# Start-up and first-blocks schedule of sequence 0: load order and pacing, engine warm-up, layer-norm split, projection and retention interleave

A Trainium2 kernel in raw Bass for eight cores, reviewed for correctness before it was run.

## The reference

~~~python
import numpy as np
import jax
import jax.numpy as jnp
def _softmax(x, axis=-1):
    return jax.nn.softmax(x, axis=axis)
def _gelu(x):
    return jax.nn.gelu(x, approximate=True)
def _silu(x):
    return jax.nn.silu(x)
def _sigmoid(x):
    return jax.nn.sigmoid(x)
def _layernorm(x, axis=-1, eps=1e-5):
    m = jnp.mean(x, axis=axis, keepdims=True)
    v = jnp.var(x, axis=axis, keepdims=True)
    return (x - m) / jnp.sqrt(v + eps)
def _scatter_add(tgt, idx, src, axis=0):
    return tgt.at[idx].add(src)
def _segment_sum(src, seg, n):
    return jax.ops.segment_sum(src, seg, n)
kernel_name = 'mk_recurrent_d1_jaxref_1024_1e9bef'
def setup_inputs(seed: int = 0):
    np.random.seed(seed)
    _w = jnp.asarray
    def _L0_attn_setup():
        import jax, jax.numpy as jnp
        import numpy as np
        D_MODEL = 1024
        NUM_HEADS = 4
        KEY_DIM = 1024
        VALUE_DIM = 2048
        HEAD_QK = KEY_DIM // NUM_HEADS
        HEAD_V = VALUE_DIM // NUM_HEADS
        EPS = 1e-05
        CHUNK = 64
        ROPE_BASE = 10000.0
        def apply_rotary(q, k):
            n, d = (q.shape[1], q.shape[-1])
            inv_freq = 1.0 / ROPE_BASE ** (jnp.arange(0, d, 2, dtype=jnp.float32) / d)
            t = jnp.arange(n, dtype=jnp.float32)
            freqs = jnp.outer(t, inv_freq)
            cos = jnp.cos(freqs)[None, :, None, :]
            sin = jnp.sin(freqs)[None, :, None, :]
            def rot(x):
                x1, x2 = jnp.split(x, 2, axis=-1)
                return jnp.concatenate([x1 * cos - x2 * sin, x2 * cos + x1 * sin], axis=-1)
            return (rot(q), rot(k))
        def chunk_retention(q, k, v, gamma, chunk=CHUNK):
            B, H, N, dk = q.shape
            dv = v.shape[-1]
            NC = N // chunk
            qc = jnp.moveaxis(q.reshape(B, H, NC, chunk, dk), 2, 0)
            kc = jnp.moveaxis(k.reshape(B, H, NC, chunk, dk), 2, 0)
            vc = jnp.moveaxis(v.reshape(B, H, NC, chunk, dv), 2, 0)
            idx = jnp.arange(chunk)
            rel = idx[:, None] - idx[None, :]
            D = jnp.where(rel >= 0, gamma[:, None, None] ** rel, 0.0)
            cross_q = (gamma[:, None] ** (idx + 1))[None, :, :, None]
            cross_k = (gamma[:, None] ** (chunk - 1 - idx))[None, :, :, None]
            gC = (gamma ** chunk)[None, :, None, None]
            def step(S, qkv):
                qb, kb, vb = qkv
                attn = jnp.einsum('bhid,bhjd->bhij', qb, kb) * D[None]
                o_intra = jnp.einsum('bhij,bhjd->bhid', attn, vb)
                o_inter = jnp.einsum('bhid,bhde->bhie', qb * cross_q, S)
                S_new = gC * S + jnp.einsum('bhjd,bhje->bhde', kb * cross_k, vb)
                return (S_new, o_intra + o_inter)
            S0 = jnp.zeros((B, H, dk, dv), dtype=q.dtype)
            _, o = jax.lax.scan(step, S0, (qc, kc, vc))
            return jnp.moveaxis(o, 0, 2).reshape(B, H, N, dv)
        def rmsnorm(x, w):
            var = jnp.mean(x * x, axis=-1, keepdims=True)
            return x * jax.lax.rsqrt(var + EPS) * w
        key = jax.random.key(seed)
        ks = jax.random.split(key, 7)
        B, N = (2, 4096)
        s = 0.02
        return {'x': jax.random.normal(ks[0], (B, N, D_MODEL), dtype=jnp.float32), 'Wq': jax.random.normal(ks[1], (D_MODEL, D_MODEL), dtype=jnp.float32) * s, 'Wk': jax.random.normal(ks[2], (D_MODEL, D_MODEL), dtype=jnp.float32) * s, 'Wv': jax.random.normal(ks[3], (D_MODEL, VALUE_DIM), dtype=jnp.float32) * s, 'Wg': jax.random.normal(ks[4], (D_MODEL, VALUE_DIM), dtype=jnp.float32) * s, 'Wo': jax.random.normal(ks[5], (VALUE_DIM, D_MODEL), dtype=jnp.float32) * s, 'gn_weight': jnp.ones((HEAD_V,), dtype=jnp.float32)}
    _L0_attn_in = _L0_attn_setup()
    def _L0_ffn_setup():
        import jax, jax.numpy as jnp
        import numpy as np
        DIM = 1024
        HIDDEN = 3072
        SCALE = 1.0 / 127.0
        def _dequant(w_int, dtype):
            return w_int.astype(dtype) * jnp.asarray(SCALE, dtype)
        key = jax.random.key(seed)
        k_x, k_g, k_u, k_d = jax.random.split(key, 4)
        x = jax.random.normal(k_x, (4, 2048, DIM), dtype=jnp.float32)
        w_gate = jax.random.randint(k_g, (HIDDEN, DIM), -127, 128, dtype=jnp.int32)
        w_up = jax.random.randint(k_u, (HIDDEN, DIM), -127, 128, dtype=jnp.int32)
        w_down = jax.random.randint(k_d, (DIM, HIDDEN), -127, 128, dtype=jnp.int32)
        return {'x': x, 'w_gate': w_gate, 'w_up': w_up, 'w_down': w_down}
    _L0_ffn_in = _L0_ffn_setup()
    _d = {
        "L0_attn_x": _L0_attn_in["x"],
        "L0_attn_Wq": _L0_attn_in["Wq"],
        "L0_attn_Wk": _L0_attn_in["Wk"],
        "L0_attn_Wv": _L0_attn_in["Wv"],
        "L0_attn_Wg": _L0_attn_in["Wg"],
        "L0_attn_Wo": _L0_attn_in["Wo"],
        "L0_attn_gn_weight": _L0_attn_in["gn_weight"],
        "L0_ffn_w_gate": _L0_ffn_in["w_gate"],
        "L0_ffn_w_up": _L0_ffn_in["w_up"],
        "L0_ffn_w_down": _L0_ffn_in["w_down"],
    }
    _x0 = _d["L0_attn_x"]
    _d["L0_attn_x"] = jax.random.normal(jax.random.fold_in(jax.random.key(seed), 1), (16, 2048, 1024), dtype=_x0.dtype)
    del _x0
    return _d
def reference(L0_attn_x, L0_attn_Wq, L0_attn_Wk, L0_attn_Wv, L0_attn_Wg, L0_attn_Wo, L0_attn_gn_weight, L0_ffn_w_gate, L0_ffn_w_up, L0_ffn_w_down):
    def _L0_attn_ref(x, Wq, Wk, Wv, Wg, Wo, gn_weight):
        import jax, jax.numpy as jnp
        import numpy as np
        D_MODEL = 1024
        NUM_HEADS = 4
        KEY_DIM = 1024
        VALUE_DIM = 2048
        HEAD_QK = KEY_DIM // NUM_HEADS
        HEAD_V = VALUE_DIM // NUM_HEADS
        EPS = 1e-05
        CHUNK = 64
        ROPE_BASE = 10000.0
        def apply_rotary(q, k):
            n, d = (q.shape[1], q.shape[-1])
            inv_freq = 1.0 / ROPE_BASE ** (jnp.arange(0, d, 2, dtype=jnp.float32) / d)
            t = jnp.arange(n, dtype=jnp.float32)
            freqs = jnp.outer(t, inv_freq)
            cos = jnp.cos(freqs)[None, :, None, :]
            sin = jnp.sin(freqs)[None, :, None, :]
            def rot(x):
                x1, x2 = jnp.split(x, 2, axis=-1)
                return jnp.concatenate([x1 * cos - x2 * sin, x2 * cos + x1 * sin], axis=-1)
            return (rot(q), rot(k))
        def chunk_retention(q, k, v, gamma, chunk=CHUNK):
            B, H, N, dk = q.shape
            dv = v.shape[-1]
            NC = N // chunk
            qc = jnp.moveaxis(q.reshape(B, H, NC, chunk, dk), 2, 0)
            kc = jnp.moveaxis(k.reshape(B, H, NC, chunk, dk), 2, 0)
            vc = jnp.moveaxis(v.reshape(B, H, NC, chunk, dv), 2, 0)
            idx = jnp.arange(chunk)
            rel = idx[:, None] - idx[None, :]
            D = jnp.where(rel >= 0, gamma[:, None, None] ** rel, 0.0)
            cross_q = (gamma[:, None] ** (idx + 1))[None, :, :, None]
            cross_k = (gamma[:, None] ** (chunk - 1 - idx))[None, :, :, None]
            gC = (gamma ** chunk)[None, :, None, None]
            def step(S, qkv):
                qb, kb, vb = qkv
                attn = jnp.einsum('bhid,bhjd->bhij', qb, kb) * D[None]
                o_intra = jnp.einsum('bhij,bhjd->bhid', attn, vb)
                o_inter = jnp.einsum('bhid,bhde->bhie', qb * cross_q, S)
                S_new = gC * S + jnp.einsum('bhjd,bhje->bhde', kb * cross_k, vb)
                return (S_new, o_intra + o_inter)
            S0 = jnp.zeros((B, H, dk, dv), dtype=q.dtype)
            _, o = jax.lax.scan(step, S0, (qc, kc, vc))
            return jnp.moveaxis(o, 0, 2).reshape(B, H, N, dv)
        def rmsnorm(x, w):
            var = jnp.mean(x * x, axis=-1, keepdims=True)
            return x * jax.lax.rsqrt(var + EPS) * w
        B, N, _ = x.shape
        H = NUM_HEADS
        q1 = (x @ Wq).reshape(B, N, H, HEAD_QK)
        k1 = (x @ Wk).reshape(B, N, H, HEAD_QK)
        q1, k1 = apply_rotary(q1, k1)
        q = jnp.transpose(q1, (0, 2, 1, 3)) * HEAD_QK ** (-0.5)
        k = jnp.transpose(k1, (0, 2, 1, 3))
        v = jnp.transpose((x @ Wv).reshape(B, N, H, HEAD_V), (0, 2, 1, 3))
        gamma = 1.0 - jnp.exp2(-5.0 - jnp.arange(H, dtype=jnp.float32))
        o = chunk_retention(q, k, v, gamma)
        o = jnp.transpose(o, (0, 2, 1, 3))
        o = rmsnorm(o, gn_weight)
        g = jax.nn.silu(x @ Wg)
        o = o.reshape(B, N, VALUE_DIM) * g
        return o @ Wo
    def _L0_ffn_ref(x, w_gate, w_up, w_down):
        import jax, jax.numpy as jnp
        import numpy as np
        DIM = 1024
        HIDDEN = 3072
        SCALE = 1.0 / 127.0
        def _dequant(w_int, dtype):
            return w_int.astype(dtype) * jnp.asarray(SCALE, dtype)
        wg = _dequant(w_gate, x.dtype)
        wu = _dequant(w_up, x.dtype)
        wd = _dequant(w_down, x.dtype)
        gate = jnp.einsum('bsd,hd->bsh', x, wg)
        up = jnp.einsum('bsd,hd->bsh', x, wu)
        h = jax.nn.silu(gate) * up
        return jnp.einsum('bsh,dh->bsd', h, wd)
    x = L0_attn_x
    xn = _layernorm(x, axis=-1)
    s = _L0_attn_ref(xn, L0_attn_Wq, L0_attn_Wk, L0_attn_Wv, L0_attn_Wg, L0_attn_Wo, L0_attn_gn_weight)
    g = _silu(_L0_ffn_ref(xn, L0_ffn_w_gate, L0_ffn_w_up, L0_ffn_w_down))
    x = x + s * g
    return x
~~~

## The kernel before

This version passed the check below.

~~~python
import numpy as np
import ml_dtypes
import concourse.bass as bass
import concourse.mybir as mybir
from concourse.bass_utils import run_bass_kernel_spmd
BF = ml_dtypes.bfloat16
F32 = mybir.dt.float32
BF16 = mybir.dt.bfloat16
I32 = mybir.dt.int32
AF = mybir.ActivationFunctionType
ALU = mybir.AluOpType
NCORE = 8
SEQ = 2
T = 2048
D = 1024
H = 4
DV = 512
KC = D // 128
HID = 3072
HM = HID // 128
NB = 4
NCH = 16
EPS = 1e-5
Q127 = 1.0 / 127.0
SQRT2 = 1.4142135623730951
MAGIC = float(0x5F3759DF)
GAMMAS = [1.0 - 2.0 ** (-5.0 - h) for h in range(H)]
GC = [g ** 128 for g in GAMMAS]
class Sem:
    def __init__(self, nc, name):
        self.h = nc.alloc_semaphore(name)
        self.n = 0
class Lane:
    def __init__(self):
        self.q = []
        self.seen = {}
    def wait(self, *toks):
        for tok in toks:
            if tok is None:
                continue
            sem, v = tok
            if v <= 0 or self.seen.get(sem, 0) >= v:
                continue
            self.seen[sem] = v
            self.q.append((None, sem, v))
    def do(self, fn, sem=None, k=1):
        self.q.append((fn, sem, k))
        if sem is None:
            return None
        sem.n += k
        return (sem, sem.n)
    def replay(self, eng):
        for fn, sem, k in self.q:
            if fn is None:
                eng.wait_ge(sem.h, k)
            else:
                ins = fn(eng)
                if sem is not None:
                    ins.then_inc(sem.h, k)
def _host_consts():
    f = np.arange(128, dtype=np.float64)
    inv_freq = 1.0 / (10000.0 ** (2.0 * f / 256.0))
    ang = np.outer(inv_freq, np.arange(T, dtype=np.float64))
    cosb = np.cos(ang).astype(BF)
    sinb = np.sin(ang).astype(BF)
    j = np.arange(128)
    idm = np.zeros((128, 256), dtype=np.float64)
    idm[:, 0:128] = np.eye(128)
    idm[:, 128:256] = (j[None, :] >= j[:, None])
    sml = np.zeros((128, 8), dtype=np.float64)
    for h in range(H):
        sml[:, h] = GAMMAS[h] ** (127.0 - j)
        c = GAMMAS[h] ** (j + 1.0) / 16.0
        sml[:, 4 + h] = 1024.0 * EPS / (c * c)
    return cosb, sinb, idm.astype(BF), sml.astype(np.float32)
def build_nc():
    nc = bass.Bass("TRN2", target_bir_lowering=False)
    DT = nc.dram_tensor
    x_d = DT("x", [SEQ * T, D], F32, kind="ExternalInput")
    wq_d = DT("wq", [H, 128, 2048], F32, kind="ExternalInput")
    wk_d = DT("wk", [H, 128, 2048], F32, kind="ExternalInput")
    wv_d = DT("wv", [H, 128, 4096], F32, kind="ExternalInput")
    wg_d = DT("wgt", [H, 128, 4096], F32, kind="ExternalInput")
    wo_d = DT("wo", [128, 16 * D], F32, kind="ExternalInput")
    gn_d = DT("gn", [128, 4], F32, kind="ExternalInput")
    fgw_d = DT("fgw", [HM, 128, D], I32, kind="ExternalInput")
    fuw_d = DT("fuw", [HM, 128, D], I32, kind="ExternalInput")
    fdw_d = DT("fdw", [128, HM * D], I32, kind="ExternalInput")
    cos_d = DT("cosb", [128, T], BF16, kind="ExternalInput")
    sin_d = DT("sinb", [128, T], BF16, kind="ExternalInput")
    idm_d = DT("idm", [128, 256], BF16, kind="ExternalInput")
    sml_d = DT("sml", [128, 8], F32, kind="ExternalInput")
    wgu_bf = DT("wgu_bf", [HM, 128, 2048], BF16, kind="Internal")
    og_sp = DT("og_sp", [SEQ * NCH, 128, 2048], BF16, kind="Internal")
    out_d = DT("out", [SEQ * T, D], F32, kind="ExternalOutput")
    base = (nc.sbuf_base + 31) // 32 * 32
    room = (nc.sbuf_usable_end - base) // 32 * 32
    nc.alloc_sbuf_tensor("arena", [128, room // 2], BF16)
    pos = [base]
    def at(name, cols, dt, offset):
        return nc.alloc_sbuf_tensor_at(name, [128, cols], dt, offset=offset)
    def take(nbytes):
        o = pos[0]
        pos[0] += (nbytes + 31) // 32 * 32
        assert pos[0] <= base + room, (pos[0], base + room)
        return o
    def new(name, cols, dt):
        return at(name, cols, dt, take(cols * (4 if dt == F32 else 2)))
    cos_sb = new("cos_sb", T, BF16)
    sin_sb = new("sin_sb", T, BF16)
    idm_sb = new("idm_sb", 256, BF16)
    sml_sb = new("sml_sb", 8, F32)
    gn_sb = new("gn_sb", 4, F32)
    ss_sb = new("ss_sb", 4, F32)
    st_sb = new("st_sb", 2 * 12, F32)
    mv_sb = new("mv_sb", 2 * 2, F32)
    nl_sb = new("nl_sb", 2 * 4, F32)
    nr_sb = new("nr_sb", 4 * 4, F32)
    xnT = new("xnT", KC * T, BF16)
    o_wo = take(32768)
    wo_sb = at("wo_sb", 16 * D, BF16, o_wo)
    xa = at("xa", 8 * D, F32, o_wo)
    r1 = take(24576)
    wgu = at("wgu", 6 * 2048, BF16, r1)
    r2 = take(49152)
    wd_sb = at("wd_sb", HM * D, BF16, r2)
    WB = []
    for nm, o in (("A", r1), ("B", r2), ("C", r2 + 24576)):
        WB.append((at("wq" + nm, 2048, BF16, o), at("wk" + nm, 2048, BF16, o + 4096),
                   at("wv" + nm, 4096, BF16, o + 8192), at("wg" + nm, 4096, BF16, o + 16384)))
    r3 = take(24576)
    hT = at("hT", HM * 512, BF16, r3)
    BL = []
    for i in range(2):
        o = r3 + 12288 * i
        BL.append((at(f"qT{i}", 1024, BF16, o), at(f"kT{i}", 1024, BF16, o + 2048),
                   at(f"vt{i}", 2048, BF16, o + 4096), at(f"gg{i}", 2048, BF16, o + 8192)))
    z1 = take(8192)
    ogl = at("ogl", 2 * 2048, BF16, z1)
    Sb = [at("S0", 1024, BF16, z1), at("S1", 1024, BF16, z1 + 2048)]
    eraw = at("eraw", 2 * 1024, BF16, z1 + 4096)
    z2 = take(8192)
    ropeA = at("ropeA", 1024, BF16, z2)
    ropeB = at("ropeB", 1024, BF16, z2 + 2048)
    og = at("og", 4 * 512, BF16, z2 + 4096)
    z3 = take(4096)
    ktok = at("ktok", 2 * 1024, BF16, z3)
    ox = [at("ox0", D, F32, z3), at("ox1", D, F32, z2), at("ox2", D, F32, z2 + 4096)]
    z4 = take(4096)
    g2 = at("g2", D, F32, z4)
    atm = at("atm", 2 * 128, BF16, z4)
    dump = at("dump", 512, BF16, z4 + 512)
    st0 = at("st0", 4 * 12, F32, z4 + 1536)
    mv0 = at("mv0", 4 * 2, F32, z4 + 1536 + 256)
    nl0 = at("nl0", 20, F32, z4 + 1536 + 320)
    sg = new("sg", 3 * 512, BF16)
    xl = new("xl", 2 * D, F32)
    xn = new("xn", 2 * D, BF16)
    ring = [nc.alloc_psum_tensor(f"R{i}", [128, 512], F32) for i in range(4)]
    OA = nc.alloc_psum_tensor("OA", [128, 1024], F32)
    U = nc.alloc_psum_tensor("U", [128, 1024], F32)
    S = {n: Sem(nc, n) for n in (
        "pe act dve poolc const gn wo0 "
        "xl0 xl1 xa0 xa1 xa2 xa3 xa4 xa5 xa6 xa7 ox0 ox1 ox2 st0 st1 st2 "
        "ogs0 ogs1 ogs2 ogs3 kt0 kt1 xt0 xt1 xt2 xt3 ogl0 ogl1 cs0 cs1 cs2 cs3 "
        "wgu0 wgu1 wgu2 wgu3 wgu4 wgu5 wdb wdc pc0 pc1 pc2 pc3 "
        "wqA wkA wvA wgA wqB wkB wvB wgB wqC wkC wvC wgC").split()}
    PE, ACT, DVE, POOL, SP = Lane(), Lane(), Lane(), Lane(), Lane()
    sPE, sACT, sDVE, sPC = S["pe"], S["act"], S["dve"], S["poolc"]
    def dma(lane, sem, out, in_):
        return lane.do(lambda e: e.dma_start(out=out, in_=in_), sem, 16)
    def dma_t(sem, out, in_):
        return SP.do(lambda e: e.dma_start_transpose(out=out, in_=in_), sem, 16)
    ring_free = [None] * 4
    ring_i = [0]
    free = {"U": None, ("O", 0): None, ("O", 1): None}
    g2_free = [None]
    w_tok = {}
    w_use = [None] * 3
    xn_tok = {}
    xl_tok, xl_free = [None] * 2, [None] * 2
    xn_free = [None] * 2
    blk_free = [dict(q=None, k=None, v=None, g=None) for _ in range(2)]
    rope_tok, v_tok, g_tok = {}, {}, {}
    rope_last = [None]
    ox_tok, ox_free = [None] * 3, [None] * 3
    kt_tok, kt_free = {}, [None] * 2
    eraw_free = [None] * 2
    t_const = [None]
    gn_tok = [None]
    def consts():
        for o_, i_ in ((idm_sb, idm_d), (sml_sb, sml_d)):
            t_const[0] = dma(SP, S["const"], o_[:, :], i_[:, :])
    def gn_load():
        gn_tok[0] = dma(SP, S["gn"], gn_sb[:, :], gn_d[:, :])
    cs_tok = [None] * NB
    def cs_load(n):
        for o_, i_ in ((cos_sb, cos_d), (sin_sb, sin_d)):
            cs_tok[n] = dma(SP, S[f"cs{n}"], o_[:, n * 512:(n + 1) * 512], i_[:, n * 512:(n + 1) * 512])
    def rsqrt16(lane, sem, tok, v, y, a, z):
        lane.wait(tok)
        t = lane.do(lambda e: e.tensor_scalar(out=y.bitcast(I32), in0=v.bitcast(I32), scalar1=-0.5,
                                              scalar2=MAGIC, op0=ALU.mult, op1=ALU.add), sem)
        for p, q, c in ((y, z, -3.0), (z, y, -12.0)):
            lane.wait(t)
            t = lane.do(lambda e, p=p: e.tensor_scalar(out=a, in0=p, scalar1=p, scalar2=v,
                                                       op0=ALU.mult, op1=ALU.mult), sem)
            lane.wait(t)
            t = lane.do(lambda e, p=p, q=q, c=c: e.tensor_scalar(out=q, in0=a, scalar1=c, scalar2=p,
                                                                 op0=ALU.add, op1=ALU.mult), sem)
        return t
    def ln_load(s, t):
        b = t % 2
        SP.wait(xl_free[b])
        row = s * T + t * 128
        xl_tok[b] = dma(SP, S[f"xl{b}"], xl[:, b * D:(b + 1) * D], x_d[row:row + 128, :])
    def ln_norm(s, t):
        b = t % 2
        xs = xl[:, b * D:(b + 1) * D]
        DVE.wait(xl_tok[b])
        DVE.do(lambda e: e.bn_stats(out=st_sb[:, b * 12:b * 12 + 6], in_=xs[:, 0:512]))
        t0 = DVE.do(lambda e: e.bn_stats(out=st_sb[:, b * 12 + 6:b * 12 + 12], in_=xs[:, 512:1024]), sDVE)
        DVE.wait(t0)
        t1 = DVE.do(lambda e: e.bn_aggr(out=mv_sb[:, b * 2:b * 2 + 2], in_=st_sb[:, b * 12:b * 12 + 12]), sDVE)
        DVE.wait(t1)
        v_ = nl_sb[:, b * 4:b * 4 + 1]
        t2 = DVE.do(lambda e: e.tensor_scalar(out=v_, in0=mv_sb[:, b * 2 + 1:b * 2 + 2],
                                              scalar1=256.0, scalar2=256.0 * EPS, op0=ALU.mult, op1=ALU.add), sDVE)
        t2 = rsqrt16(DVE, sDVE, t2, v_, nl_sb[:, b * 4 + 1:b * 4 + 2], nl_sb[:, b * 4 + 2:b * 4 + 3],
                     nl_sb[:, b * 4 + 3:b * 4 + 4])
        DVE.wait(t2, xn_free[b])
        t3 = DVE.do(lambda e: e.tensor_scalar(out=xn[:, b * D:(b + 1) * D], in0=xs,
                                              scalar1=mv_sb[:, b * 2:b * 2 + 1],
                                              scalar2=nl_sb[:, b * 4 + 1:b * 4 + 2],
                                              op0=ALU.subtract, op1=ALU.mult), sDVE)
        xl_free[b] = t3
        return t3
    xa_tok, xa_free = [None] * 8, [None] * 8
    def xa_load(t):
        q = t % 8
        SP.wait(xa_free[q])
        xa_tok[q] = dma(SP, S[f"xa{q}"], xa[:, q * D:(q + 1) * D], x_d[t * 128:(t + 1) * 128, :])
    st_last = [None] * 4
    def ln0_stats(t):
        c = t % 4
        xs = xa[:, (t % 8) * D:(t % 8 + 1) * D]
        DVE.wait(xa_tok[t % 8], st_last[c])
        DVE.do(lambda e: e.bn_stats(out=st0[:, c * 12:c * 12 + 6], in_=xs[:, 0:512]))
        t0 = DVE.do(lambda e: e.bn_stats(out=st0[:, c * 12 + 6:c * 12 + 12], in_=xs[:, 512:1024]), sDVE)
        DVE.wait(t0)
        st_last[c] = DVE.do(lambda e: e.bn_aggr(out=mv0[:, c * 2:c * 2 + 2],
                                                in_=st0[:, c * 12:c * 12 + 12]), sDVE)
    def ln0_chain(c0, m):
        v, y, z, a, nb = (nl0[:, o + c0:o + c0 + m] for o in (0, 4, 8, 12, 16))
        mv = mv0[:, 2 * c0:2 * (c0 + m)].rearrange("p (t w) -> p w t", w=2)
        DVE.wait(st_last[c0 + m - 1])
        t = DVE.do(lambda e: e.tensor_scalar(out=v, in0=mv[:, 1, :], scalar1=256.0, scalar2=256.0 * EPS,
                                             op0=ALU.mult, op1=ALU.add), sDVE)
        DVE.wait(t)
        t = DVE.do(lambda e: e.tensor_scalar(out=y.bitcast(I32), in0=v.bitcast(I32), scalar1=-0.5,
                                             scalar2=MAGIC, op0=ALU.mult, op1=ALU.add), sDVE)
        for p, q, k in ((y, z, -3.0), (z, y, -12.0)):
            DVE.wait(t)
            t = DVE.do(lambda e, p=p: e.tensor_mul(out=a, in0=p, in1=p), sDVE)
            DVE.wait(t)
            t = DVE.do(lambda e: e.tensor_mul(out=a, in0=a, in1=v), sDVE)
            DVE.wait(t)
            t = DVE.do(lambda e, p=p, q=q, k=k: e.scalar_tensor_tensor(out=q, in0=a, scalar=k, in1=p,
                                                                       op0=ALU.add, op1=ALU.mult), sDVE)
        DVE.wait(t)
        return DVE.do(lambda e: e.scalar_tensor_tensor(out=nb, in0=mv[:, 0, :], scalar=-1.0, in1=y,
                                                       op0=ALU.mult, op1=ALU.mult), sDVE)
    def ln0_apply(t, t_chain):
        c, b = t % 4, t % 2
        xs = xa[:, (t % 8) * D:(t % 8 + 1) * D]
        dst = xn[:, b * D:(b + 1) * D]
        if b == 0:
            DVE.wait(t_chain, xn_free[b])
            tok = DVE.do(lambda e: e.tensor_scalar(out=dst, in0=xs, scalar1=mv0[:, c * 2:c * 2 + 1],
                                                   scalar2=nl0[:, 4 + c:5 + c],
                                                   op0=ALU.subtract, op1=ALU.mult), sDVE)
        else:
            ACT.wait(t_chain, xn_free[b])
            tok = ACT.do(lambda e: e.activation(out=dst, in_=xs, func=AF.Identity, scale=nl0[:, 4 + c:5 + c],
                                                bias=nl0[:, 16 + c:17 + c]), sACT)
        xa_free[t % 8] = tok
        st_last[c] = tok
        return tok
    def ln_trans_pe(t, t_norm):
        b = t % 2
        r = ring_i[0] % 4
        ring_i[0] += 1
        X = ring[r][:, :].bitcast(BF16)
        PE.wait(t_const[0], t_norm, ring_free[r])
        def tr(e):
            for k in range(KC):
                ins = e.transpose(X[:, k * 128:(k + 1) * 128],
                                  xn[:, b * D + k * 128:b * D + (k + 1) * 128], idm_sb[:, 0:128])
            return ins
        t_pe = PE.do(tr, sPE)
        xn_free[b] = t_pe
        ACT.wait(t_pe)
        dst = xnT[:, :].rearrange("p (k t) -> p k t", k=KC)[:, :, t * 128:(t + 1) * 128]
        src = X.rearrange("p (k t) -> p k t", k=KC)
        ring_free[r] = ACT.do(lambda e: e.copy(out=dst, in_=src), sACT)
        xn_tok[(0, t)] = ring_free[r]
    def ln_trans(s, t, t_norm, t_room=None):
        b = t % 2
        SP.wait(t_norm, t_room)
        dst = xnT[:, :].rearrange("p (k t) -> p k t", k=KC)[:, :, t * 128:(t + 1) * 128]
        xn_tok[(s, t)] = xn_free[b] = dma_t(S[f"xt{t % 4}"], dst, xn[:, b * D:(b + 1) * D])
    def group(mm, *toks):
        r = ring_i[0] % 4
        ring_i[0] += 1
        PE.wait(ring_free[r], *toks)
        def go(e):
            for k in range(KC):
                l, m = mm(k)
                ins = e.matmul(ring[r][:, :], l, m, start=(k == 0), stop=(k == KC - 1))
            return ins
        return r, PE.do(go, sPE)
    def g_qk(s, bi, which, d):
        h, n = bi // 4, bi % 4
        wi = (0, 1, 2, 1)[h]
        w = WB[wi][which]
        r, tok = group(lambda k: (w[:, k * 256 + d * 128:k * 256 + (d + 1) * 128],
                                  xnT[:, k * T + n * 512:k * T + (n + 1) * 512]),
                       w_tok[(s, h, which)], *(xn_tok[(s, 4 * n + u)] for u in range(4)))
        e0 = which * 1024 + d * 512
        ACT.wait(tok, eraw_free[which])
        t_ev = ACT.do(lambda e: e.copy(out=eraw[:, e0:e0 + 512], in_=ring[r][:, :]), sACT)
        ring_free[r] = t_ev
        if d == 1:
            rope(s, bi, which, t_ev)
    def rope(s, bi, which, t_ev):
        n, sl = bi % 4, bi % 2
        er = eraw[:, which * 1024:(which + 1) * 1024].rearrange("p (d t) -> p d t", d=2)
        c_ = cos_sb[:, n * 512:(n + 1) * 512].unsqueeze(1).to_broadcast([128, 2, 512])
        s_ = sin_sb[:, n * 512:(n + 1) * 512].unsqueeze(1).to_broadcast([128, 2, 512])
        A3 = ropeA[:, :].rearrange("p (d t) -> p d t", d=2)
        B3 = ropeB[:, :].rearrange("p (d t) -> p d t", d=2)
        dst = BL[sl][which]
        DVE.wait(cs_tok[n], t_ev, rope_last[0])
        DVE.do(lambda e: e.tensor_mul(out=A3, in0=er, in1=c_))
        t1 = DVE.do(lambda e: e.tensor_mul(out=B3, in0=er, in1=s_), sDVE)
        eraw_free[which] = t1
        DVE.wait(t1, blk_free[sl]["q" if which == 0 else "k"])
        DVE.do(lambda e: e.tensor_sub(out=dst[:, 0:512], in0=ropeA[:, 0:512], in1=ropeB[:, 512:1024]))
        rope_tok[(s, bi, which)] = DVE.do(
            lambda e: e.tensor_add(out=dst[:, 512:1024], in0=ropeA[:, 512:1024], in1=ropeB[:, 0:512]), sDVE)
        rope_last[0] = rope_tok[(s, bi, which)]
        if which == 1:
            SP.wait(rope_last[0], kt_free[sl], ox_free[0])
            kt_tok[(s, bi)] = dma_t(S[f"kt{sl}"], ktok[:, sl * 1024:(sl + 1) * 1024].rearrange("p (c t) -> p c t", c=8),
                                    dst[:, :])
    def g_vg(s, bi, which, cc):
        h, n, sl = bi // 4, bi % 4, bi % 2
        wi = (0, 1, 2, 1)[h]
        w = WB[wi][which]
        t0 = n * 512 + cc * 128
        r, tok = group(lambda k: (xnT[:, k * T + t0:k * T + t0 + 128], w[:, k * 512:(k + 1) * 512]),
                       w_tok[(s, h, which)], xn_tok[(s, 4 * n + cc)])
        dst = BL[sl][which][:, cc * 512:(cc + 1) * 512]
        if which == 2:
            ACT.wait(t_const[0], tok, blk_free[sl]["v"])
            t_ev = ACT.do(lambda e: e.activation(out=dst, in_=ring[r][:, :], func=AF.Identity,
                                                 scale=sml_sb[:, h:h + 1]), sACT)
            v_tok[(s, bi, cc)] = t_ev
        else:
            ACT.wait(tok, blk_free[sl]["g"])
            t_ev = ACT.do(lambda e: e.activation(out=dst, in_=ring[r][:, :], func=AF.Silu), sACT)
            g_tok[(s, bi, cc)] = t_ev
        ring_free[r] = t_ev
        if which == 3 and cc == 3:
            w_use[wi] = tok
    def proj(s, bi, g):
        if g < 4:
            g_qk(s, bi, g // 2, g % 2)
        else:
            g_vg(s, bi, 2 if g < 8 else 3, g % 4)
    class Ret:
        def __init__(self, s):
            self.s = s
            self.m, self.u, self.o, self.st, self.sq, self.og, self.r = ({} for _ in range(7))
            self.store = [None] * 4
            self.og_room = ox_free[2]
        def where(self, i):
            h, c = i // 16, i % 16
            bi = h * 4 + c // 4
            return h, c, bi, c % 4, bi % 2
        def scores(self, i):
            h, c, bi, cc, sl = self.where(i)
            qT, kT = BL[sl][0], BL[sl][1]
            r = ring_i[0] % 4
            ring_i[0] += 1
            PE.wait(rope_tok[(self.s, bi, 0)], rope_tok[(self.s, bi, 1)], ring_free[r])
            def sc(e):
                for d in range(2):
                    o = d * 512 + cc * 128
                    ins = e.matmul(ring[r][:, 0:128], kT[:, o:o + 128], qT[:, o:o + 128],
                                   start=(d == 0), stop=(d == 1))
                return ins
            t_at = PE.do(sc, sPE)
            DVE.wait(t_const[0], t_at, self.o.get(i - 2), g2_free[0])
            a = (i % 2) * 128
            self.m[i] = DVE.do(lambda e: e.scalar_tensor_tensor(
                out=atm[:, a:a + 128], in0=ring[r][:, 0:128], scalar=float(1.0 / GC[h]),
                in1=idm_sb[:, 128:256], op0=ALU.mult, op1=ALU.mult), sDVE)
            ring_free[r] = self.m[i]
        def upd(self, i):
            h, c, bi, cc, sl = self.where(i)
            if c == 15:
                return
            vt = BL[sl][2]
            b = sl * 1024 + cc * 128
            PE.wait(kt_tok[(self.s, bi)], v_tok[(self.s, bi, cc)], free["U"])
            def um(e):
                for d in range(2):
                    ins = e.matmul(U[:, d * 512:(d + 1) * 512], ktok[:, b + d * 512:b + d * 512 + 128],
                                   vt[:, cc * 512:(cc + 1) * 512], start=True, stop=True)
                return ins
            self.u[i] = PE.do(um, sPE)
            if cc == 3 or c == 14:
                kt_free[sl] = self.u[i]
            DVE.wait(self.u[i], self.o.get(i - 1))
            dst, src = Sb[(c + 1) % 2], Sb[c % 2]
            if c == 0:
                self.st[i + 1] = DVE.do(lambda e: e.tensor_copy(out=dst[:, :], in_=U[:, :]), sDVE)
            else:
                DVE.wait(self.st[i])
                self.st[i + 1] = DVE.do(lambda e: e.scalar_tensor_tensor(
                    out=dst[:, :], in0=src[:, :], scalar=float(GC[h]), in1=U[:, :],
                    op0=ALU.mult, op1=ALU.add), sDVE)
            free["U"] = self.st[i + 1]
        def out(self, i):
            h, c, bi, cc, sl = self.where(i)
            qT, vt = BL[sl][0], BL[sl][2]
            a = (i % 2) * 128
            ob = (i % 2) * 512
            PE.wait(self.m[i], v_tok[(self.s, bi, cc)], free["O", i % 2])
            if c > 0:
                PE.wait(self.st[i])
            def om(e):
                ins = e.matmul(OA[:, ob:ob + 512], atm[:, a:a + 128], vt[:, cc * 512:(cc + 1) * 512],
                               start=True, stop=(c == 0))
                if c > 0:
                    for d in range(2):
                        o = d * 512 + cc * 128
                        ins = e.matmul(OA[:, ob:ob + 512], qT[:, o:o + 128],
                                       Sb[c % 2][:, d * 512:(d + 1) * 512], start=False, stop=(d == 1))
                return ins
            self.o[i] = PE.do(om, sPE)
            ACT.wait(self.o[i], self.og.get(i - 4), self.sq.get(i - 1), g2_free[0])
            self.sq[i] = ACT.do(lambda e: e.activation(
                out=dump[:, :], in_=OA[:, ob:ob + 512], func=AF.Square, scale=SQRT2,
                accum_out=ss_sb[:, i % 4:i % 4 + 1]), sACT)
            q = i % 4
            POOL.wait(t_const[0], self.sq[i], self.og.get(i - 4))
            v_ = nr_sb[:, 4 * q:4 * q + 1]
            t = POOL.do(lambda e: e.tensor_scalar(
                out=v_, in0=ss_sb[:, q:q + 1], scalar1=sml_sb[:, 4 + h:5 + h], scalar2=None,
                op0=ALU.add), sPC)
            self.r[i] = rsqrt16(POOL, sPC, t, v_, nr_sb[:, 4 * q + 1:4 * q + 2],
                                nr_sb[:, 4 * q + 2:4 * q + 3], nr_sb[:, 4 * q + 3:4 * q + 4])
            if cc == 3:
                for w in "qkv":
                    blk_free[sl][w] = self.o[i]
            for f in paced.get((self.s, i), ()):
                f()
        def gate(self, i):
            h, c, bi, cc, sl = self.where(i)
            gg = BL[sl][3]
            q = i % 4
            DVE.wait(self.r[i], g_tok[(self.s, bi, cc)], self.store[i % 4], self.og_room)
            b, ob = (i % 4) * 512, (i % 2) * 512
            self.og[i] = DVE.do(lambda e: e.scalar_tensor_tensor(
                out=og[:, b:b + 512], in0=OA[:, ob:ob + 512], scalar=nr_sb[:, 4 * q + 1:4 * q + 2],
                in1=gg[:, cc * 512:(cc + 1) * 512], op0=ALU.mult, op1=ALU.mult), sDVE)
            free["O", i % 2] = self.og[i]
            if cc == 3:
                blk_free[sl]["g"] = self.og[i]
            SP.wait(self.og[i])
            self.store[i % 4] = dma(SP, S[f"ogs{i % 4}"], og_sp[self.s * NCH + c, :, h * 512:(h + 1) * 512],
                                    og[:, b:b + 512])
        def slot(self, j):
            i, part = j // 3, j % 3
            if self.s == 0 and j < 0:
                return
            u = j % 12 if self.s == 0 and j < 18 else -1
            if u == 10:
                self.gate(i - 1)
                return
            if 0 <= u < 6:
                if u == 1:
                    self.scores(i)
                    if i:
                        self.gate(i - 1)
                elif u == 2:
                    self.scores(i + 1)
                elif u == 3:
                    self.upd(i - 1)
                    self.out(i - 1)
                elif u == 4:
                    self.scores(i + 1)
                    self.gate(i - 1)
                elif u == 5:
                    self.upd(i)
                    self.out(i)
                return
            if part == 0:
                if 0 <= i < 64:
                    self.upd(i)
            elif part == 1:
                if 0 <= i + 1 < 64:
                    self.scores(i + 1)
                if 0 <= i - 1 < 64:
                    self.gate(i - 1)
            else:
                if 0 <= i < 64:
                    self.out(i)
    w_src = ((wq_d, "wq"), (wk_d, "wk"), (wv_d, "wv"), (wg_d, "wg"))
    def w_load(s, h, which, j):
        wi = (0, 1, 2, 1)[h]
        src, p = w_src[which]
        POOL.wait(w_use[wi])
        w_tok[(s, h, which)] = dma(POOL, S[p + "ABC"[wi]], WB[wi][which][:, j * 1024:(j + 1) * 1024],
                                   src[h, :, j * 1024:(j + 1) * 1024])
    def w_pieces(s, h):
        return [(s, h, w, j) for w in (2, 3, 0, 1) for j in range(4 if w > 1 else 2)]
    pc_tok = [None] * 4
    def precast(m, up):
        q = m // 6
        pc_tok[q] = dma(POOL, S[f"pc{q}"], wgu_bf[m, :, up * 1024:(up + 1) * 1024], (fgw_d, fuw_d)[up][m, :, :])
    wo_tok = [None]
    def wo_load(k):
        POOL.wait(*xa_free)
        wo_tok[0] = dma(POOL, S["wo0"], wo_sb[:, k * D:(k + 1) * D], wo_d[:, k * D:(k + 1) * D])
    def wo_scale():
        POOL.wait(wo_tok[0], gn_tok[0])
        for k in range(16):
            wo_tok[0] = POOL.do(lambda e, k=k: e.tensor_scalar(
                out=wo_sb[:, k * D:(k + 1) * D], in0=wo_sb[:, k * D:(k + 1) * D],
                scalar1=gn_sb[:, k % 4:k % 4 + 1], scalar2=2.0, op0=ALU.mult, op1=ALU.mult), sPC)
    def wd_load(m):
        up = m // 12
        POOL.wait(w_use[1 + up])
        wd_tok[up] = dma(POOL, S["wdc" if up else "wdb"], wd_sb[:, m * D:(m + 1) * D], fdw_d[:, m * D:(m + 1) * D])
    paced = {}
    def pace(s, first, last, fns):
        for n, f in enumerate(fns):
            paced.setdefault((s, first + n * (last - first + 1) // len(fns)), []).append(f)
    for s_ in range(SEQ):
        for h_, first, last in ((1, 0, 7), (2, 16, 23), (3, 30, 37)):
            pace(s_, first, last, [lambda a=a: w_load(*a) for a in w_pieces(s_, h_)])
        pace(s_, 46, 61, [lambda m=m: wd_load(m) for m in range(12, 24)])
    pieces = [lambda m=m, up=up: precast(m, up) for m in range(HM) for up in range(2)]
    pace(0, 8, 15, pieces[0:16])
    pace(0, 24, 29, pieces[16:28])
    pace(0, 30, 37, pieces[28:32])
    pace(0, 38, 45, [lambda k=k: wo_load(k) for k in range(16)])
    pace(0, 46, 61, pieces[32:48])
    wgu_tok = [None] * 6
    wgu_free = [None] * 6
    wd_tok = {}
    h_tok = {}
    sg_free = [None] * 3
    f_last = [None]
    n_wgu = [0]
    def wgu_load(m):
        q = n_wgu[0] % 6
        n_wgu[0] += 1
        SP.wait(wgu_free[q], pc_tok[m // 6])
        wgu_tok[q] = dma(SP, S[f"wgu{q}"], wgu[:, q * 2048:(q + 1) * 2048], wgu_bf[m, :, :])
    def gate_up(s, b, m, up):
        q = m % 6
        w0 = q * 2048 + up * 1024
        r, tok = group(lambda k: (wgu[:, w0 + k * 128:w0 + (k + 1) * 128],
                                  xnT[:, k * T + b * 512:k * T + (b + 1) * 512]),
                       wgu_tok[q])
        g0 = (m % 3) * 512
        if not up:
            ACT.wait(tok, sg_free[m % 3])
            t_ev = ACT.do(lambda e: e.activation(out=sg[:, g0:g0 + 512], in_=ring[r][:, :],
                                                 func=AF.Silu, scale=Q127), sACT)
            ring_free[r] = t_ev
            h_tok["g", m] = t_ev
        else:
            wgu_free[q] = tok
            DVE.wait(tok, h_tok["g", m], f_last[0])
            if b == 0:
                DVE.wait(*(blk_free[m // 12][w] for w in "qkvg"))
            t_ev = DVE.do(lambda e: e.tensor_mul(out=hT[:, m * 512:(m + 1) * 512], in0=sg[:, g0:g0 + 512],
                                                 in1=ring[r][:, :]), sDVE)
            ring_free[r] = t_ev
            sg_free[m % 3] = t_ev
            h_tok[m] = t_ev
        return tok
    ogl_tok, ogl_free = [None] * 2, [None] * 2
    def ogl_load(s, t, ret):
        q = t % 2
        SP.wait(ogl_free[q], *ret.store)
        ogl_tok[q] = dma_t(S[f"ogl{q}"], ogl[:, q * 2048:(q + 1) * 2048].rearrange("p (c t) -> p c t", c=16),
                           og_sp[s * NCH + t, :, :])
    def ox_load(s, t):
        q = t % 3
        row = s * T + t * 128
        SP.wait(ox_free[q])
        ox_tok[q] = dma(SP, S[f"ox{q}"], ox[q][:, :], x_d[row:row + 128, :])
    def tile_out(s, b, tt):
        t = b * 4 + tt
        PE.wait(free["U"], wd_tok[0], wd_tok[1])
        n_last = [None]
        def fm(e, k):
            for n in range(2):
                ins = e.matmul(U[:, n * 512:(n + 1) * 512],
                               hT[:, k * 512 + tt * 128:k * 512 + (tt + 1) * 128],
                               wd_sb[:, k * D + n * 512:k * D + (n + 1) * 512],
                               start=(k == 0), stop=(k == HM - 1))
            return ins
        for k in range(HM):
            PE.wait(h_tok[k])
            n_last[0] = PE.do(lambda e, k=k: fm(e, k), sPE if k == HM - 1 else None)
        t_f = n_last[0]
        f_last[0] = t_f
        ACT.wait(t_f, g2_free[0])
        t_g = ACT.do(lambda e: e.activation(out=g2[:, :], in_=U[:, :], func=AF.Silu,
                                            scale=Q127 * Q127), sACT)
        free["U"] = t_g
        PE.wait(ogl_tok[t % 2], wo_tok[0], free["O", 0], free["O", 1])
        def sm(e):
            for k in range(16):
                for n in range(2):
                    ins = e.matmul(OA[:, n * 512:(n + 1) * 512],
                                   ogl[:, (t % 2) * 2048 + k * 128:(t % 2) * 2048 + (k + 1) * 128],
                                   wo_sb[:, k * D + n * 512:k * D + (n + 1) * 512],
                                   start=(k == 0), stop=(k == 15))
            return ins
        t_s = PE.do(sm, sPE)
        ogl_free[t % 2] = t_s
        DVE.wait(t_s, t_g)
        t_m = DVE.do(lambda e: e.tensor_mul(out=g2[:, :], in0=g2[:, :], in1=OA[:, :]), sDVE)
        free["O", 0] = free["O", 1] = t_m
        DVE.wait(t_m, ox_tok[t % 3])
        t_a = DVE.do(lambda e: e.tensor_add(out=ox[t % 3][:, :], in0=ox[t % 3][:, :], in1=g2[:, :]), sDVE)
        g2_free[0] = t_a
        SP.wait(t_a)
        row = s * T + t * 128
        ox_free[t % 3] = dma(SP, S[f"st{t % 3}"], out_d[row:row + 128, :], ox[t % 3][:, :])
        return t_f, t_s
    xa_load(0)
    consts()
    for t in range(1, 4):
        xa_load(t)
    POOL.wait(xa_tok[2])
    for a_ in w_pieces(0, 0):
        w_load(*a_)
    SP.wait(w_tok[(0, 0, 0)])
    cs_load(0)
    for t in range(4, 8):
        xa_load(t)
    gn_load()
    ln_tok = {}
    def ln0_pair(t):
        ln0_stats(t)
        ln0_stats(t + 1)
        t_c = ln0_chain(t % 4, 2)
        ln_tok[t] = ln0_apply(t, t_c)
        ln_tok[t + 1] = ln0_apply(t + 1, t_c)
    ln0_pair(0)
    ln_trans_pe(0, ln_tok[0])
    ln_trans_pe(1, ln_tok[1])
    ln0_pair(2)
    cs_load(1)
    for t in range(8, 12):
        xa_load(t)
    def ln0_step(bi, n):
        t = 4 * (bi + 1)
        if bi == 0:
            if n in (2, 3):
                ln_trans_pe(n, ln_tok[n])
            elif n == 8:
                ln0_pair(t)
            elif n == 10:
                ln_trans(0, t, ln_tok[t])
                ln_trans(0, t + 1, ln_tok[t + 1])
                ln0_pair(t + 2)
            return
        if bi == 1 and n in (1, 2):
            ln_trans(0, 5 + n, ln_tok[5 + n])
        if bi == 3:
            return
        if n == 0:
            cs_load(bi + 1)
        if n < 4:
            ln0_stats(t + n)
            if n == 3:
                ln_tok["c"] = ln0_chain(0, 4)
        elif n in (4, 7):
            for u in range(2):
                tt = t + u + (2 if n == 7 else 0)
                ln_tok[tt] = ln0_apply(tt, ln_tok["c"])
                if tt + 4 < NCH:
                    xa_load(tt + 4)
        elif n in (5, 6, 8, 9):
            tt = t + (5, 6, 8, 9).index(n)
            ln_trans(0, tt, ln_tok[tt])
    for s in range(SEQ):
        ret = Ret(s)
        for bi in range(16):
            for n, g in enumerate((4, 5, 6, 7, 8, 9, 10, 11, 0, 1, 2, 3) if s == 0 and bi < 2 else range(12)):
                if s == 0 and bi < 3:
                    ln0_step(bi, n)
                ret.slot((bi - 1) * 12 + n)
                proj(s, bi, g)
            if bi >= 10:
                if bi == 10:
                    for q in range(6):
                        wgu_free[q] = w_use[0]
                    n_wgu[0] = 0
                wgu_load(bi - 10)
        for b in range(NB):
            for m in range(HM):
                for up in range(2):
                    if b == 0:
                        ret.slot(180 + 2 * m + up)
                    gu_last = gate_up(s, b, m, up)
                if m + 6 < HM:
                    wgu_load(m + 6)
                if b == 0 and 1 <= m < 13:
                    POOL.wait(h_tok["g", m])
                    wd_load(m - 1)
                if s == 0 and b == 0 and m == 13:
                    wo_scale()
                if m == 18:
                    if b == 0:
                        ogl_free[0] = ogl_free[1] = ret.o[63]
                        SP.wait(rope_tok[(s, 15, 0)], rope_tok[(s, 15, 1)], *ret.store)
                    ogl_load(s, 4 * b, ret)
                    ogl_load(s, 4 * b + 1, ret)
                    ox_load(s, 4 * b)
                    if s + 1 < SEQ:
                        if b == 0:
                            ln_load(s + 1, 0)
                            ln_load(s + 1, 1)
            if b < NB - 1:
                for m in range(6):
                    wgu_load(m)
            elif s + 1 < SEQ:
                w_use[0] = wgu_free[5]
                for a_ in w_pieces(s + 1, 0):
                    w_load(*a_)
            for tt in range(4):
                t = 4 * b + tt
                if tt < 3:
                    ox_load(s, t + 1)
                t_f, t_s = tile_out(s, b, tt)
                if tt < 2:
                    ogl_load(s, t + 2, ret)
                if s + 1 < SEQ:
                    ln_trans(s + 1, t, ln_norm(s + 1, t), gu_last)
                    if t + 2 < NCH:
                        ln_load(s + 1, t + 2)
        if s + 1 < SEQ:
            for i in range(2):
                blk_free[i] = dict(q=f_last[0], k=f_last[0], v=f_last[0], g=f_last[0])
            eraw_free[0] = eraw_free[1] = t_s
            w_use[1] = w_use[2] = f_last[0]
            DVE.wait(ox_free[1])
    SP.wait(*ox_free)
    with nc.Block() as blk:
        @blk.sync
        def _(e):
            SP.replay(e)
        @blk.tensor
        def _(e):
            PE.replay(e)
        @blk.scalar
        def _(e):
            ACT.replay(e)
        @blk.vector
        def _(e):
            DVE.replay(e)
        @blk.gpsimd
        def _(e):
            POOL.replay(e)
    return nc
_NC_CACHE = None
def kernel(L0_attn_x, L0_attn_Wq, L0_attn_Wk, L0_attn_Wv, L0_attn_Wg,
           L0_attn_Wo, L0_attn_gn_weight, L0_ffn_w_gate, L0_ffn_w_up,
           L0_ffn_w_down):
    global _NC_CACHE
    f32 = lambda a: np.asarray(a, dtype=np.float32)
    i32 = lambda a: np.asarray(a, dtype=np.int32)
    C = np.ascontiguousarray
    x = f32(L0_attn_x)
    def heads(w, n):
        return C(f32(w).reshape(KC, 128, H, n).transpose(2, 1, 0, 3).reshape(H, 128, KC * n))
    wq, wk = heads(L0_attn_Wq, 256), heads(L0_attn_Wk, 256)
    wv, wg = heads(L0_attn_Wv, 512), heads(L0_attn_Wg, 512)
    wo = C(f32(L0_attn_Wo).reshape(16, 128, D).transpose(1, 0, 2).reshape(128, 16 * D))
    gn = C(f32(L0_attn_gn_weight).reshape(4, 128).T)
    def ffn(w):
        return C(i32(w).reshape(HM, 128, KC, 128).transpose(0, 3, 2, 1).reshape(HM, 128, D))
    fgw, fuw = ffn(L0_ffn_w_gate), ffn(L0_ffn_w_up)
    fdw = C(i32(L0_ffn_w_down).T.reshape(HM, 128, D).transpose(1, 0, 2).reshape(128, HM * D))
    cosb, sinb, idm, sml = _host_consts()
    if _NC_CACHE is None:
        _NC_CACHE = build_nc()
    nc = _NC_CACHE
    in_maps = []
    for c in range(NCORE):
        in_maps.append({
            "x": C(x[c * SEQ:(c + 1) * SEQ].reshape(SEQ * T, D)),
            "wq": wq, "wk": wk, "wv": wv, "wgt": wg, "wo": wo, "gn": gn,
            "fgw": fgw, "fuw": fuw, "fdw": fdw,
            "cosb": cosb, "sinb": sinb, "idm": idm, "sml": sml,
        })
    res = run_bass_kernel_spmd(nc, in_maps, core_ids=list(range(NCORE)))
    outs = [r["out"].reshape(SEQ, T, D) for r in res.results]
    return np.concatenate(outs, axis=0)
~~~

## The change

The change shortens the cold start of sequence 0. The first x tiles, constants and head-0 weights are loaded in the order of their use, with later x loads held back until half of the gate weight has arrived, while dummy matmuls and one small Silu warm TensorE and the activation table. Projections of the first four blocks run in the order v, q, k, gate, so the ordinary retention slot schedule can serve sequence 0 from its start and the special case goes away. Layer-norm for later tiles is spread between the projections, with most of the normalising moved to ScalarE.

~~~diff
--- before.py
+++ after.py
@@ -269,13 +269,13 @@
                                                                        op0=ALU.add, op1=ALU.mult), sDVE)
         DVE.wait(t)
         return DVE.do(lambda e: e.scalar_tensor_tensor(out=nb, in0=mv[:, 0, :], scalar=-1.0, in1=y,
                                                        op0=ALU.mult, op1=ALU.mult), sDVE)
-    def ln0_apply(t, t_chain):
+    def ln0_apply(t, t_chain, act):
         c, b = t % 4, t % 2
         xs = xa[:, (t % 8) * D:(t % 8 + 1) * D]
         dst = xn[:, b * D:(b + 1) * D]
-        if b == 0:
+        if not act:
             DVE.wait(t_chain, xn_free[b])
             tok = DVE.do(lambda e: e.tensor_scalar(out=dst, in0=xs, scalar1=mv0[:, c * 2:c * 2 + 1],
                                                    scalar2=nl0[:, 4 + c:5 + c],
                                                    op0=ALU.subtract, op1=ALU.mult), sDVE)
@@ -483,31 +483,8 @@
             self.store[i % 4] = dma(SP, S[f"ogs{i % 4}"], og_sp[self.s * NCH + c, :, h * 512:(h + 1) * 512],
                                     og[:, b:b + 512])
         def slot(self, j):
             i, part = j // 3, j % 3
-            if self.s == 0 and j < 0:
-                return
-            u = j % 12 if self.s == 0 and j < 18 else -1
-            if u == 10:
-                self.gate(i - 1)
-                return
-            if 0 <= u < 6:
-                if u == 1:
-                    self.scores(i)
-                    if i:
-                        self.gate(i - 1)
-                elif u == 2:
-                    self.scores(i + 1)
-                elif u == 3:
-                    self.upd(i - 1)
-                    self.out(i - 1)
-                elif u == 4:
-                    self.scores(i + 1)
-                    self.gate(i - 1)
-                elif u == 5:
-                    self.upd(i)
-                    self.out(i)
-                return
             if part == 0:
                 if 0 <= i < 64:
                     self.upd(i)
             elif part == 1:
@@ -525,9 +502,9 @@
         POOL.wait(w_use[wi])
         w_tok[(s, h, which)] = dma(POOL, S[p + "ABC"[wi]], WB[wi][which][:, j * 1024:(j + 1) * 1024],
                                    src[h, :, j * 1024:(j + 1) * 1024])
     def w_pieces(s, h):
-        return [(s, h, w, j) for w in (2, 3, 0, 1) for j in range(4 if w > 1 else 2)]
+        return [(s, h, w, j) for w in ((2, 0, 1, 3) if (s, h) == (0, 0) else (0, 1, 2, 3)) for j in range(4 if w > 1 else 2)]
     pc_tok = [None] * 4
     def precast(m, up):
         q = m // 6
         pc_tok[q] = dma(POOL, S[f"pc{q}"], wgu_bf[m, :, up * 1024:(up + 1) * 1024], (fgw_d, fuw_d)[up][m, :, :])
@@ -646,73 +623,74 @@
         SP.wait(t_a)
         row = s * T + t * 128
         ox_free[t % 3] = dma(SP, S[f"st{t % 3}"], out_d[row:row + 128, :], ox[t % 3][:, :])
         return t_f, t_s
-    xa_load(0)
-    consts()
-    for t in range(1, 4):
-        xa_load(t)
-    POOL.wait(xa_tok[2])
-    for a_ in w_pieces(0, 0):
-        w_load(*a_)
-    SP.wait(w_tok[(0, 0, 0)])
-    cs_load(0)
-    for t in range(4, 8):
-        xa_load(t)
-    gn_load()
+    def warm(n):
+        PE.wait(t_const[0])
+        for _ in range(n):
+            PE.do(lambda e: e.matmul(ring[3][:, 0:256], idm_sb[:, 0:128], idm_sb[:, :], start=True, stop=True))
     ln_tok = {}
     def ln0_pair(t):
         ln0_stats(t)
         ln0_stats(t + 1)
         t_c = ln0_chain(t % 4, 2)
-        ln_tok[t] = ln0_apply(t, t_c)
-        ln_tok[t + 1] = ln0_apply(t + 1, t_c)
+        for u in range(2):
+            ln_tok[t + u] = ln0_apply(t + u, t_c, u == 1)
+    xa_load(0)
+    xa_load(1)
+    consts()
+    xa_load(2)
+    xa_load(3)
+    cs_load(0)
+    POOL.wait(xa_tok[0])
+    for a_ in w_pieces(0, 0):
+        w_load(*a_)
+        if a_[2:] == (3, 1):
+            t_half = w_tok[(0, 0, 3)]
+    ACT.wait(t_const[0])
+    ACT.do(lambda e: e.activation(out=dump[:, 0:128], in_=idm_sb[:, 0:128], func=AF.Silu))
+    warm(32)
     ln0_pair(0)
     ln_trans_pe(0, ln_tok[0])
     ln_trans_pe(1, ln_tok[1])
+    warm(16)
     ln0_pair(2)
+    SP.wait(t_half)
+    for t in range(4, 8):
+        xa_load(t)
     cs_load(1)
     for t in range(8, 12):
         xa_load(t)
+    gn_load()
     def ln0_step(bi, n):
         t = 4 * (bi + 1)
         if bi == 0:
-            if n in (2, 3):
-                ln_trans_pe(n, ln_tok[n])
-            elif n == 8:
-                ln0_pair(t)
-            elif n == 10:
-                ln_trans(0, t, ln_tok[t])
-                ln_trans(0, t + 1, ln_tok[t + 1])
-                ln0_pair(t + 2)
-            return
-        if bi == 1 and n in (1, 2):
-            ln_trans(0, 5 + n, ln_tok[5 + n])
-        if bi == 3:
-            return
-        if n == 0:
+            if n in (1, 2):
+                ln_trans_pe(n + 1, ln_tok[n + 1])
+            elif n > 9:
+                u = t + 2 * (n - 10)
+                ln0_pair(u)
+                ln_trans(0, u, ln_tok[u])
+                ln_trans(0, u + 1, ln_tok[u + 1])
+        elif n == 0:
             cs_load(bi + 1)
-        if n < 4:
-            ln0_stats(t + n)
-            if n == 3:
-                ln_tok["c"] = ln0_chain(0, 4)
-        elif n in (4, 7):
-            for u in range(2):
-                tt = t + u + (2 if n == 7 else 0)
-                ln_tok[tt] = ln0_apply(tt, ln_tok["c"])
-                if tt + 4 < NCH:
-                    xa_load(tt + 4)
-        elif n in (5, 6, 8, 9):
-            tt = t + (5, 6, 8, 9).index(n)
-            ln_trans(0, tt, ln_tok[tt])
+        elif n < 5:
+            ln0_stats(t + n - 1)
+        elif n == 6:
+            ln_tok["c"] = ln0_chain(0, 4)
+        elif n in (7, 9):
+            for u in (t + n - 7, t + n - 6):
+                ln_trans(0, u, ln0_apply(u, ln_tok["c"], True))
+                if u + 4 < NCH:
+                    xa_load(u + 4)
     for s in range(SEQ):
         ret = Ret(s)
         for bi in range(16):
-            for n, g in enumerate((4, 5, 6, 7, 8, 9, 10, 11, 0, 1, 2, 3) if s == 0 and bi < 2 else range(12)):
+            for n, g in enumerate((4, 5, 6, 7, 0, 1, 2, 3, 8, 9, 10, 11) if s == 0 and bi < 4 else range(12)):
+                ret.slot((bi - 1) * 12 + n)
+                proj(s, bi, g)
                 if s == 0 and bi < 3:
                     ln0_step(bi, n)
-                ret.slot((bi - 1) * 12 + n)
-                proj(s, bi, g)
             if bi >= 10:
                 if bi == 10:
                     for q in range(6):
                         wgu_free[q] = w_use[0]
~~~

## The check

The check is the build for the chip, then a run in the instruction-level simulator with its race detector on. The run must end, and the outputs must be finite and agree with the reference within bounds. The ways it can end:

A. it passes
B. a data race: two accesses to the same memory (SBUF, PSUM or DRAM) that nothing orders, a PSUM bank conflict among them
C. a semaphore race: a wait that different increments can meet, or an increment or clear that is not ordered with a wait and can change what the wait sees
D. deadlock or hang: instructions wait on each other for ever, whether the build finds the cycle, the simulator stops, or the run times out
E. NaN or inf turns up in an output or on the way
F. wrong values: finite, but they differ from the reference by more than the check allows
G. a read of memory that was never written or still holds another tile's data, or an access out of bounds
H. the build refuses the kernel: no space, an operand or instruction that the hardware rules do not allow, or a check of the builder such as low-precision accumulation
I. the chip stops the program with an error

## The review, before the run

**Load order and semaphores.** All cross-engine order rests on `Lane` tokens, each a cumulative semaphore value. Most DMA semaphores carry either one DMA at a time or a batch waited for at its total:
- `const` and `cs{n}` are waited at 32 of 32.
- `pc{q}` is waited at 192 of 192.
- `wo0` is waited at 256 of 256.
- Each `xa`, `xt`, `ogs` and `kt` semaphore gets its next DMA only after the previous completion has been observed.

The new start-up breaks this pattern once. `w_pieces(0, 0)` queues four gate-weight DMAs back to back on POOL, all incrementing `wgA`, with `w_use[0]` still `None`, so nothing separates them. `if a_[2:] == (3, 1): t_half = w_tok[(0, 0, 3)]` captures `(wgA, 32)`, and `SP.wait(t_half)` waits for 32 while 64 increments are in flight.

The Trainium skill's page "DMA: Bandwidth & Descriptors" says that DMAs are not completed in order and that an intermediate value does not tell which bytes have landed. Pieces 2 and 3, or fractions of all four, can meet the wait. No data depends on it, since SP only paces `xa_load(4)` onward. The wait is still ambiguous, which is what a semaphore check looks for. The old line waited for `w_tok[(0, 0, 0)]`, which was 32 of 32 on `wqA`.

**Warm matmuls.** `warm` writes `ring[3][:, 0:256]` with no semaphore, 32 and then 16 times. The ring index reaches 3 only at block 0, n = 1, after transposes on banks 0 and 1 and a group on bank 2. No engine reads bank 3 before that group, which starts with `start=True`. Only TensorE program order separates the writes, and matmuls complete in program order. The residual doubt is small.

**Warm Silu.** It writes `dump[:, 0:128]` without an increment. The next writer is the Square of `out(0)`. That waits for `o[0]`, whose PE instruction waited for a later ACT token (`v_tok`), so the two are ordered. `dump` ends at z4+1536, where `st0` begins, so they do not overlap.

**Layer-norm buffers.** Tiles 0–3 go through `ln0_pair` and the PE transposes, 4–7 at block 0, n = 10 and 11, 8–11 in block 1, and 12–15 in block 2. Each `ln0_stats` waits for `st_last[c]`, the previous apply, so `mv0` and `nl0` are not overwritten under an ACT reader. Each apply waits for `xn_free[b]`. `xa_load(12)` waits for the apply of tile 4. Tokens exist in Python before use: `ln_trans_pe(2)` is emitted after n = 1 and the v group for tile 2 is at n = 2.

**Retention slots.** For negative j only j = -2 acts: `scores(0)` at n = 10, after q and k rope at n = 5 and n = 7. `gate(0)` comes at block 1, n = 4, after its `g_tok` at block 0, n = 8. For block 2, v is written at n = 0 and waits for `o[3]`, emitted at block 1, n = 11. The gate projection stays last, so `w_use` still marks the final reader.

**Deadlock.** SP's hold depends only on POOL, which waits only for `xa_tok[0]`, issued first. ACT's apply of tile 10 waits for SP's transpose of tile 8. SP may first wait for `og[1]`, which needs `sq[1]`, earlier on ACT. No cycle appears.

**Numerics and shapes.** The ACT normalisation uses `nb` = -mean·rstd as before. The 256-column warm output fits one bank, and no formula changed.

The least trusted place is `SP.wait(t_half)`.

Chances: A 0.26, B 0.06, C 0.60, D 0.03, E 0.01, F 0.01, G 0.01, H 0.01, I 0.01

Forecast: C

## The result

The version failed with a semaphore race.

~~~text
SemaphoreRace: SP (I-110) waits for semaphore $154 wgA >= 32, which can be met by Pool (I-16879) (incremented it to 16), Pool (I-16880) (incremented it to 32) and also by Pool (I-16881) (incremented it to 48), Pool (I-16882) (incremented it to 64): on hardware the wait may pass after either.
~~~

## The repair

A later version passed the same check. Against the failing version:

~~~diff
--- before.py
+++ after.py
@@ -160,7 +160,7 @@
     OA = nc.alloc_psum_tensor("OA", [128, 1024], F32)
     U = nc.alloc_psum_tensor("U", [128, 1024], F32)
     S = {n: Sem(nc, n) for n in (
-        "pe act dve poolc const gn wo0 "
+        "pe act dve poolc const gn wo0 wgH "
         "xl0 xl1 xa0 xa1 xa2 xa3 xa4 xa5 xa6 xa7 ox0 ox1 ox2 st0 st1 st2 "
         "ogs0 ogs1 ogs2 ogs3 kt0 kt1 xt0 xt1 xt2 xt3 ogl0 ogl1 cs0 cs1 cs2 cs3 "
         "wgu0 wgu1 wgu2 wgu3 wgu4 wgu5 wdb wdc pc0 pc1 pc2 pc3 "
@@ -177,6 +177,7 @@
     g2_free = [None]
     w_tok = {}
     w_use = [None] * 3
+    w_half = [None]
     xn_tok = {}
     xl_tok, xl_free = [None] * 2, [None] * 2
     xn_free = [None] * 2
@@ -359,7 +360,7 @@
         w = WB[wi][which]
         t0 = n * 512 + cc * 128
         r, tok = group(lambda k: (xnT[:, k * T + t0:k * T + t0 + 128], w[:, k * 512:(k + 1) * 512]),
-                       w_tok[(s, h, which)], xn_tok[(s, 4 * n + cc)])
+                       w_tok[(s, h, which)], w_half[0] if which == 3 else None, xn_tok[(s, 4 * n + cc)])
         dst = BL[sl][which][:, cc * 512:(cc + 1) * 512]
         if which == 2:
             ACT.wait(t_const[0], tok, blk_free[sl]["v"])
@@ -500,7 +501,8 @@
         wi = (0, 1, 2, 1)[h]
         src, p = w_src[which]
         POOL.wait(w_use[wi])
-        w_tok[(s, h, which)] = dma(POOL, S[p + "ABC"[wi]], WB[wi][which][:, j * 1024:(j + 1) * 1024],
+        first = (s, h, which) == (0, 0, 3) and j < 2
+        w_tok[(s, h, which)] = dma(POOL, S["wgH" if first else p + "ABC"[wi]], WB[wi][which][:, j * 1024:(j + 1) * 1024],
                                    src[h, :, j * 1024:(j + 1) * 1024])
     def w_pieces(s, h):
         return [(s, h, w, j) for w in ((2, 0, 1, 3) if (s, h) == (0, 0) else (0, 1, 2, 3)) for j in range(4 if w > 1 else 2)]
@@ -645,7 +647,7 @@
     for a_ in w_pieces(0, 0):
         w_load(*a_)
         if a_[2:] == (3, 1):
-            t_half = w_tok[(0, 0, 3)]
+            w_half[0] = w_tok[(0, 0, 3)]
     ACT.wait(t_const[0])
     ACT.do(lambda e: e.activation(out=dump[:, 0:128], in_=idm_sb[:, 0:128], func=AF.Silu))
     warm(32)
@@ -654,7 +656,7 @@
     ln_trans_pe(1, ln_tok[1])
     warm(16)
     ln0_pair(2)
-    SP.wait(t_half)
+    SP.wait(w_half[0])
     for t in range(4, 8):
         xa_load(t)
     cs_load(1)
~~~

## Which parts matter

Each of these was run through the same check:

- only the part of the repair at lines 163 to 163 (from `"pe act dve poolc const gn wo0 "`) of the failing version: failed with a semaphore race, as before
- only the part of the repair at lines 180 to 180 (from `xn_tok = {}`) of the failing version: failed with a semaphore race, as before
- the repair without its part at lines 362 to 362 (from `w_tok[(s, h, which)], xn_tok[(s, 4 * n + cc)])`) of the failing version: passed the check
- the repair without its part at lines 503 to 503 (from `w_tok[(s, h, which)] = dma(POOL, S[p + "ABC"[wi]], WB[wi][which][:, j `) of the failing version: failed with a semaphore race, as before
- the repair without its part at lines 648 to 648 (from `t_half = w_tok[(0, 0, 3)]`) of the failing version: passed the check

## Why

The fault is a wait for half of a batch of DMAs that all count on one semaphore.

`w_load` sends every piece of a head's gate weight to `S[p + "ABC"[wi]]`, which is `wgA` for head 0. `w_pieces(0, 0)` yields four gate pieces, j = 0 to 3. `POOL.wait(w_use[wi])` does nothing between them, because `w_use[0]` is still `None`. So POOL queues four DMAs back to back, and they carry the counter to 16, 32, 48 and 64.

The changed code takes the token in the middle of that run:

`if a_[2:] == (3, 1):`
`t_half = w_tok[(0, 0, 3)]`

At that moment the token is `(wgA, 32)`, and later `SP.wait(t_half)` waits for 32. The value is meant to stand for pieces 0 and 1. Nothing holds pieces 2 and 3 back until SP has waited, so their increments can also bring the counter to 32. The message lists exactly this: Pool I-16879 and I-16880 (to 16 and 32), "and also by" I-16881 and I-16882 (to 48 and 64).

The version before waited on `w_tok[(0, 0, 0)]`. That is `wqA` at 32, with two pieces of 16 in that batch, so no other increment in flight could meet it.

**What the repair does.** The cure is a second semaphore. The line `first = (s, h, which) == (0, 0, 3) and j < 2` and the changed `dma` call after it send pieces 0 and 1 to `wgH`; the declaration of `wgH` lets that name exist. SP then waits for `wgH` at 32 of 32, and `wgA` receives only pieces 2 and 3 in this batch. The repair without its part at line 503 failed as before, so this part is necessary as long as SP's wait on the half is kept. The declaration alone failed as before, and so did the `w_half` list alone. This cures the ambiguity and does not hide it: the waited value is now the total of its semaphore.

**The other parts.** Holding the token in `w_half[0]` instead of `t_half` carries it to `g_vg`. Without the part at line 648, `w_half[0]` stays `None`, so both SP's hold and the extra PE wait vanish, and that version passed. The check therefore does not need the pacing wait at all.

The extra wait in `g_vg`, `w_half[0] if which == 3 else None`, does not remove the reported message; the repair without it passed. It names the count of pieces 0 and 1, which the split has moved to `wgH`. After the split, `w_tok[(0, 0, 3)]` ends as `(wgA, 32)` and counts pieces 2 and 3 only, while the gate group multiplies by `w[:, k * 512:(k + 1) * 512]` for all eight k. Columns 0 to 2047, k = 0 to 3, come from pieces 0 and 1.

The Trainium skill's page "DMA: Bandwidth & Descriptors" says that DMAs through one queue are not ordered on completion. Read by itself, that rule would have PE wait for `wgH` too. Nothing shown explains why the check accepted the two versions without this wait.

**Not settled.** Deleting `SP.wait(t_half)` from the failing version, or having SP wait for the full 64, should also remove the message, at the cost of the intended pacing; not run. Keeping `t_half` and adding only the semaphore split and the `g_vg` wait was also not run.

## On a chip

On a chip the ambiguous wait could let SP go on before pieces 0 and 1 had landed, but in the failing version that would only shift when the later x loads and the rest of SP's queue behind the wait start. By the code, the xa buffers do not depend on the gate weight, and PE itself waits for `wgA` at 64 before reading it. That the count of 32 can be made up of any of the four DMAs rests on the skill page "DMA: Bandwidth & Descriptors".

## The review in hindsight

The review chose the right letter and the right line. The deciding step was to set the waited value against the total in flight: "`SP.wait(t_half)` waits for 32 while 64 increments are in flight", after noting that `w_use[0]` is `None`, so nothing separates the four DMAs. It had first listed several other shared DMA semaphores with their waits at full count, which made the one partial wait stand out. The comparison with the old wait on `wqA`, 32 of 32, showed that the change brought it in.

It also saw that no data depends on the wait and still forecast C, because the check judges whether a wait is ambiguous and not only whether data is harmed. The tool message names the same semaphore, the same value and the same four increments. The runs show no flaw in that argument.

## What to carry to other kernels

When a change takes a token in the middle of a batch of DMAs on one semaphore, compare the waited value with everything that may already be in flight on it. A value below that total is ambiguous where nothing holds the uncounted DMAs back until the counted completions have been observed, even when the wait only paces loads and protects no data. Give the part to be waited for its own semaphore and wait for its full count. Then revisit every consumer of the whole batch, since its old token now counts only the remainder; a passing check did not prove that this was done here.
